# A change to a kernel

A Trainium2 kernel in Tile. Each change is traced through the code before it is run; then its result is given, and at the end why.

## The kernel

This version passes the check below.

~~~python
import math
from contextlib import ExitStack
import concourse.bass as bass
import concourse.tile as tile
from concourse import mybir
from concourse.bass import ts
from concourse.masks import make_identity
from concourse._compat import with_exitstack
F32 = mybir.dt.float32
U32 = mybir.dt.uint32
U8 = mybir.dt.uint8
AF = mybir.ActivationFunctionType
ALU = mybir.AluOpType
AX = mybir.AxisListType
P = 128
EPS = 1e-5
NEG = 1e30
SCALING = 2.0
@with_exitstack
def kernel_body(
    ctx: ExitStack,
    tc: tile.TileContext,
    x: bass.AP,
    mem: bass.AP,
    mask: bass.AP,
    w_t: bass.AP,
    ar_t: bass.AP,
    lb: bass.AP,
    out: bass.AP,
):
    nc = tc.nc
    B, S, D = x.shape
    M = mem.shape[1]
    O = w_t.shape[1]
    ER = lb.shape[0]
    E = ar_t.shape[1] - ER
    R = ER // E
    KD = D // P
    HB = 512
    NH = O // HB
    NT = B * S // P
    TPB = S // P
    QD = D // 4
    NB = 32
    xf = x.rearrange("b s d -> (b s) d")
    of = out.rearrange("b s d -> (b s) d")
    memf = mem.rearrange("b m d -> (b m) d")
    NP = NT // 2
    PPB = TPB // 2
    KH = KD // 2
    ON_PE = 2
    const = ctx.enter_context(tc.tile_pool(name="const", bufs=1))
    xpool = ctx.enter_context(tc.tile_pool(name="xpool", bufs=5))
    spool = ctx.enter_context(tc.tile_pool(name="spool", bufs=4))
    wide = ctx.enter_context(tc.tile_pool(name="wide", bufs=2))
    sums = ctx.enter_context(tc.tile_pool(name="sums", bufs=1))
    memp = ctx.enter_context(tc.tile_pool(name="memp", bufs=2))
    small = ctx.enter_context(tc.tile_pool(name="small", bufs=3))
    dram = ctx.enter_context(tc.tile_pool(name="dram", bufs=3, space=bass.MemoryType.DRAM))
    ps_at = ctx.enter_context(tc.tile_pool(name="ps_at", bufs=1, space=bass.MemoryType.PSUM))
    ps_rt = ctx.enter_context(tc.tile_pool(name="ps_rt", bufs=1, space=bass.MemoryType.PSUM))
    ps_ro = ctx.enter_context(tc.tile_pool(name="ps_ro", bufs=1, space=bass.MemoryType.PSUM))
    ps_po = ctx.enter_context(tc.tile_pool(name="ps_po", bufs=3, space=bass.MemoryType.PSUM))
    ps_ch = ctx.enter_context(tc.tile_pool(name="ps_ch", bufs=1, space=bass.MemoryType.PSUM))
    def load_blocked(dst, rows):
        v = rows.rearrange("(t i) d -> i t d", i=NB)
        for q in range(4):
            nc.sync.dma_start(
                out=dst[q * NB : (q + 1) * NB], in_=v[:, :, q * QD : (q + 1) * QD]
            )
    def transpose_blocked(dst, src):
        nc.vector.transpose(
            dst.rearrange("p k (t i) -> p t k i", i=NB),
            src.rearrange("p t (k i) -> p t k i", i=NB),
        )
    xts, xss = {}, {}
    def load_x(u: int):
        rows = xf[2 * u * P : (2 * u + 2) * P, :]
        xss[u] = []
        for r in range(2 if u >= ON_PE else 0):
            xs = spool.tile([P, 4, QD], F32, tag="xs", name=f"xs_{u}_{r}")
            load_blocked(xs, rows[r * P : (r + 1) * P, :])
            xss[u].append(xs)
        xt = xpool.tile([P, 2, D], F32, tag="xt", name=f"xt_{u}")
        v = rows.rearrange("(j p) d -> p j d", p=P)
        if u:
            nc.sync.dma_start(out=xt, in_=v)
        else:
            for r in range(2):
                nc.sync.dma_start(out=xt[:, r, :], in_=v[:, r, :])
        xts[u] = xt
    mems = {}
    def load_mem(b: int):
        m = memp.tile([2 * M, D], F32, tag="mem", name=f"mem_{b}")
        for h in range(2):
            nc.sync.dma_start(out=m[h * M : (h + 1) * M, :], in_=mem[b])
        mems[b] = m
    mask_u8 = const.tile([P, B * M], U8, name="mask_u8")
    nc.sync.dma_start(
        out=mask_u8, in_=mask.rearrange("b m -> (b m)").partition_broadcast(P)
    )
    load_mem(0)
    load_x(0)
    art_sb = const.tile([P, KD, ER + E], F32, name="art_sb")
    art_v = ar_t.rearrange("(q k i) c -> q i k c", q=4, i=NB)
    wt_v = w_t.rearrange("(q k i) o -> q i k o", q=4, i=NB)
    load_x(1)
    for q in range(4):
        nc.sync.dma_start(out=art_sb[q * NB : (q + 1) * NB, :, :], in_=art_v[q])
    blk = {}
    lb_sb = const.tile([ER, O], F32, name="lb_sb")
    for kh, oh in ((0, 0), (1, 0), (0, 1), (1, 1)):
        w = const.tile([P, KH, HB], F32, name=f"w{kh + 1}{oh + 1}")
        for q in range(4):
            nc.sync.dma_start(
                out=w[q * NB : (q + 1) * NB, :, :],
                in_=wt_v[q][:, kh * KH : (kh + 1) * KH, ts(oh, HB)],
            )
        blk[kh + 1, oh + 1] = w
        if (kh, oh) == (1, 0):
            nc.sync.dma_start(out=lb_sb, in_=lb)
    ident = const.tile([P, P], F32, name="ident")
    make_identity(nc, ident)
    eps_sb = const.tile([P, 2], F32, name="eps_sb")
    nc.gpsimd.memset(eps_sb[:, 0:1], EPS)
    nc.gpsimd.memset(eps_sb[:, 1:2], EPS * D)
    iota_e = const.tile([P, 2, E], F32, name="iota_e")
    for e in range(E):
        nc.gpsimd.memset(iota_e[:, :, e : e + 1], float(e))
    bias = const.tile([P, B, M], F32, name="bias")
    nc.vector.tensor_copy(bias.rearrange("p b m -> p (b m)"), mask_u8)
    valid = const.tile([P, B], F32, name="valid")
    nc.vector.tensor_reduce(valid, bias, AX.X, ALU.max)
    nc.vector.tensor_scalar(bias, bias, NEG, -NEG, ALU.mult, ALU.add)
    nc.vector.tensor_scalar(lb_sb, lb_sb, SCALING, None, ALU.mult)
    def row_stats(mv, src, name: str, parts: int = P):
        st = small.tile([P, D // HB, 6], F32, tag="st", name=f"st_{name}", bufs=4)
        for c in range(D // HB):
            nc.vector.bn_stats(st[:parts, c, :], src[:, ts(c, HB)])
        nc.vector.bn_aggr(mv, st[:parts])
    def layernorm_stats(u: int, name: str, by: float):
        mv = small.tile([P, 2, 2], F32, tag="mv_" + name, name=f"mv_{name}{u}")
        for r in range(2):
            row_stats(mv[:, r, :], xts[u][:, r, :], f"{name}{u}_{r}")
        std = small.tile([P, 2, 1], F32, tag="std_" + name, name=f"std_{name}{u}")
        e = eps_sb[:, 0:1] if by == 1 else eps_sb[:, 1:2]
        nc.scalar.activation(std, mv[:, :, 1:2], AF.Sqrt, bias=e, scale=float(by))
        rstd = small.tile([P, 2, 1], F32, tag="rstd_" + name, name=f"rstd_{name}{u}")
        nc.vector.reciprocal(rstd, std)
        return mv, rstd
    mem_ts = {}
    def transpose_pe(dst, src, name: str):
        for c in range(KD // 4):
            tr = ps_po.tile([P, 4, P], F32, tag="po", name=f"tr_{name}_{c}")
            for i in range(4):
                nc.tensor.transpose(tr[:, i, :], src[:, ts(4 * c + i, P)], ident)
            nc.scalar.copy(dst[:, 4 * c : 4 * c + 4, :], tr)
    def blocked(src):
        return src.rearrange("p (q k i) -> p k q i", q=4, i=NB)
    def prepare_mem(b: int):
        m = mems[b]
        mv = small.tile([P, 2], F32, tag="mv_mem", name=f"mv_mem_{b}")
        row_stats(mv[:M], m[:M], f"mem_{b}", M)
        for chunks in (True, False) if b == 0 else (True,):
            mc = wide.tile([P, D], F32, tag="xT", name=f"memc_{b}_{chunks}")
            nc.vector.tensor_scalar(
                mc[:M].rearrange("p (k q i) -> p k q i", q=4, i=NB) if chunks else mc[:M],
                blocked(m[:M]) if chunks else m[:M],
                mv[:M, 0:1],
                None,
                ALU.subtract,
            )
            mt = memp.tile([P, KD, M], F32, tag="memT", name=f"memT_{b}_{chunks}")
            tr = ps_at.tile([P, KD, M], F32, tag="at", name=f"trm_{b}_{chunks}")
            for k in range(KD):
                nc.tensor.transpose(tr[:, k, :], mc[:M, ts(k, P)], ident[:M, :M])
            nc.scalar.copy(mt, tr)
            mem_ts[b, chunks] = mt
        nc.gpsimd.tensor_scalar(m, m, valid[:, b : b + 1], None, ALU.mult)
    x_ts, scs, sts, ps, pts, mvs, hds, hss = {}, {}, {}, {}, {}, {}, {}, {}
    def att_turn(u: int):
        x_ts[u] = []
        for r in range(2):
            t = wide.tile([P, KD, P], F32, tag="xT", name=f"xT_{u}_{r}")
            if u < ON_PE:
                transpose_pe(t, xts[u][:, r, :], f"x{u}_{r}")
            else:
                transpose_blocked(t, xss[u][r])
            x_ts[u].append(t)
        sts[u] = layernorm_stats(u, "att", D)[1]
    def att_scores(u: int):
        mt = mem_ts[u // PPB, u >= ON_PE]
        sct = ps_at.tile([2 * M, P], F32, tag="at", name=f"sct_{u}")
        for k in range(KD):
            for r in range(2):
                nc.tensor.matmul(
                    sct[r * M : (r + 1) * M, :],
                    mt[:, k, :],
                    x_ts[u][r][:, k, :],
                    start=(k == 0),
                    stop=(k == KD - 1),
                )
        scs[u] = small.tile([2 * M, P], F32, tag="tp", name=f"scts_{u}")
        nc.scalar.copy(scs[u], sct)
    def att_softmax(u: int):
        b, rstd = u // PPB, sts.pop(u)
        sc = ps_at.tile([P, 2, M], F32, tag="at", name=f"sc_{u}")
        nc.tensor.transpose(sc.rearrange("p j m -> p (j m)"), scs.pop(u), ident)
        s = small.tile([P, 2, M], F32, tag="s", name=f"s_{u}")
        for r in range(2):
            nc.vector.scalar_tensor_tensor(
                s[:, r, :], sc[:, r, :], rstd[:, r, :], bias[:, b, :], ALU.mult, ALU.add
            )
        mx = small.tile([P, 2], F32, tag="mx", name=f"mx_{u}")
        nc.vector.tensor_reduce(mx, s, AX.X, ALU.max, negate=True)
        den = small.tile([P, 2], F32, tag="den", name=f"den_{u}")
        for r in range(2):
            nc.scalar.activation(
                s[:, r, :], s[:, r, :], AF.Exp, bias=mx[:, r : r + 1],
                accum_out=den[:, r : r + 1],
            )
        rden = small.tile([P, 2], F32, tag="rden", name=f"rden_{u}")
        nc.vector.reciprocal(rden, den)
        nc.vector.tensor_tensor(s, s, rden.unsqueeze(2).to_broadcast([P, 2, M]), ALU.mult)
        ps[u] = s
    def att_turn_p(u: int):
        ptp = ps_at.tile([2 * M, P], F32, tag="at", name=f"ptp_{u}")
        nc.tensor.transpose(ptp, ps.pop(u).rearrange("p j m -> p (j m)"), ident)
        pts[u] = small.tile([2 * M, P], F32, tag="tp", name=f"pt_{u}")
        nc.scalar.copy(pts[u], ptp)
    def att_readout(u: int, c: int):
        m = mems[u // PPB]
        ro = ps_ro.tile([P, 2, HB], F32, tag="ro", name=f"ro_{u}_{c}")
        for r in range(2):
            rows = slice(r * M, (r + 1) * M)
            nc.tensor.matmul(
                ro[:, r, :], pts[u][rows, :], m[rows, ts(c, HB)], start=True, stop=True
            )
        xc = xts[u][:, :, ts(c, HB)]
        nc.vector.tensor_tensor(xc, ro, xc, ALU.add)
    def att_norm(u: int):
        xt = xts[u]
        mv, rstd = layernorm_stats(u, "ffn", 1)
        hss[u] = []
        if u >= ON_PE:
            hds[u] = dram.tile([2 * P, D], F32, tag="hd", name=f"hd_{u}")
        for r in range(2):
            h = wide.tile([P, D], F32, tag="h", name=f"h_{u}_{r}")
            nc.vector.tensor_scalar(
                h.rearrange("p (k q i) -> p k q i", q=4, i=NB) if u < ON_PE else h,
                blocked(xt[:, r, :]) if u < ON_PE else xt[:, r, :],
                mv[:, r, 0:1],
                rstd[:, r, :],
                ALU.subtract,
                ALU.mult,
            )
            if u < ON_PE:
                hss[u].append(h)
            else:
                nc.sync.dma_start(out=hds[u][r * P : (r + 1) * P, :], in_=h)
    hts, axls, wes, axwts, sms = {}, {}, {}, {}, {}
    def rt_load(u: int):
        for r in range(2 if u >= ON_PE else 0):
            hsw = wide.tile([P, D], F32, tag="hs", name=f"hs_{u}_{r}")
            hs = hsw.rearrange("p (t c) -> p t c", t=4)
            load_blocked(hs, hds[u][r * P : (r + 1) * P, :])
            hss[u].append(hs)
    def rt_turn(u: int):
        hts[u] = []
        for r in range(2):
            h_t = wide.tile([P, KD, P], F32, tag="hT", name=f"hT_{u}_{r}", bufs=6)
            if u < ON_PE:
                transpose_pe(h_t, hss[u][r], f"h{u}_{r}")
            else:
                transpose_blocked(h_t, hss[u][r])
            hts[u].append(h_t)
    def rt_low_rank(u: int):
        axls[u] = small.tile([P, 2, ER + E], F32, tag="axl", name=f"axl_{u}")
        pa = ps_rt.tile([P, 2, ER + E], F32, tag="rt", name=f"pa_{u}")
        for r in range(2):
            for k in range(KD):
                nc.tensor.matmul(
                    pa[:, r, :], hts[u][r][:, k, :], art_sb[:, k, :],
                    start=(k == 0), stop=(k == KD - 1),
                )
        nc.scalar.copy(axls[u], pa)
    def rt_top(u: int):
        axl = axls[u]
        top = small.tile([P, 2, 8], F32, tag="top", name=f"top_{u}")
        idx = small.tile([P, 2, 8], U32, tag="idx", name=f"idx_{u}")
        for r in range(2):
            lg = axl[:, r, ER : ER + E]
            nc.vector.max(top[:, r, :], lg)
            nc.vector.max_index(idx[:, r, :], top[:, r, :], lg)
        idf = small.tile([P, 2, 2], F32, tag="idf", name=f"idf_{u}")
        nc.vector.tensor_copy(idf, idx[:, :, 0:2])
        dl = small.tile([P, 2, 1], F32, tag="dl", name=f"dl_{u}")
        nc.vector.tensor_tensor(dl, top[:, :, 1:2], top[:, :, 0:1], ALU.subtract)
        e2 = small.tile([P, 2, 1], F32, tag="e2", name=f"e2_{u}")
        nc.scalar.activation(e2, dl, AF.Exp)
        w1 = small.tile([P, 2, 1], F32, tag="w1", name=f"w1_{u}")
        nc.vector.tensor_scalar(w1, e2, 1.0, None, ALU.add)
        nc.vector.reciprocal(w1, w1)
        w2 = small.tile([P, 2, 1], F32, tag="w2", name=f"w2_{u}")
        nc.vector.tensor_tensor(w2, w1, e2, ALU.mult)
        we = small.tile([P, 2, E], F32, tag="we", name=f"we_{u}")
        we2 = small.tile([P, 2, E], F32, tag="we2", name=f"we2_{u}")
        for t, i, w in ((we, 0, w1), (we2, 1, w2)):
            nc.vector.tensor_tensor(
                t, iota_e, idf[:, :, i : i + 1].to_broadcast([P, 2, E]), ALU.is_equal
            )
            nc.vector.tensor_tensor(t, t, w.to_broadcast([P, 2, E]), ALU.mult)
        nc.vector.tensor_tensor(we, we, we2, ALU.add)
        for r in range(2):
            ax_e = axl[:, r, :ER].rearrange("p (e r) -> p e r", r=R)
            nc.vector.tensor_tensor(
                ax_e, ax_e, we[:, r, :].unsqueeze(2).to_broadcast([P, E, R]), ALU.mult
            )
    def rt_turn_low_rank(u: int):
        axl = axls.pop(u)
        trw = ps_rt.tile([ER, 2, P], F32, tag="rt", name=f"trw_{u}")
        for r in range(2):
            nc.tensor.transpose(trw[:, r, :], axl[:, r, :ER], ident)
        axwts[u] = small.tile([ER, 2, P], F32, tag="axwt", name=f"axwt_{u}")
        nc.scalar.copy(axwts[u], trw)
    def rt_sums(u: int):
        a11, a12 = hts[u][0][:, :KH, :], hts[u][0][:, KH:, :]
        a21, a22 = hts[u][1][:, :KH, :], hts[u][1][:, KH:, :]
        s1, s2, s3, s4 = [
            sums.tile([P, KH, P], F32, tag=f"s{i}", name=f"s{i}_{u}") for i in range(1, 5)
        ]
        for o, x1, x2, op in (
            (s1, a21, a22, ALU.add),
            (s2, s1, a11, ALU.subtract),
            (s3, a11, a21, ALU.subtract),
            (s4, a12, s2, ALU.subtract),
        ):
            nc.vector.tensor_tensor(o, x1, x2, op)
        sms[u] = s1, s2, s3, s4
    def stage(u: int):
        xt, axwt = xts[u], axwts.pop(u)
        top_t, bot_t = hts.pop(u)
        a11, a12, a22 = top_t[:, :KH, :], top_t[:, KH:, :], bot_t[:, KH:, :]
        s1, s2, s3, s4 = sms.pop(u)
        rows = of[2 * u * P : (2 * u + 2) * P, :]
        rt, at = u + 1 < NP, u + 2 < NP
        def block(bank, a, w, start: bool):
            for k in range(KH):
                nc.tensor.matmul(
                    bank, a[:, k, :], w[:, k, :], start=(start and k == 0),
                    stop=(k == KH - 1), skip_group_check=True,
                )
        def lora(bank, r: int, c: int):
            nc.tensor.matmul(
                bank, axwt[:, r, :], lb_sb[:, ts(c, HB)], start=False, stop=True,
                skip_group_check=True,
            )
        def add(bank, r: int, c: int):
            xc = xt[:, r, ts(c, HB)]
            nc.vector.tensor_tensor(xc, bank, xc, ALU.add)
        def bank_of(i: int):
            return ps_po.tile([P, HB], F32, tag="po", name=f"po_{u}_{i}")
        if rt:
            rt_load(u + 1)
        if u + 3 < NP:
            load_x(u + 3)
            b = (u + 3) // PPB
            if b not in mems:
                load_mem(b)
        if at:
            att_scores(u + 2)
        chain = ps_ch.tile([P, HB], F32, tag="ch", name=f"ch_{u}")
        block(chain, a11, w11, True)
        add(chain, 0, 0)
        if at:
            att_softmax(u + 2)
        if rt:
            rt_turn(u + 1)
        b2 = bank_of(2)
        block(b2, a12, w21, True)
        lora(b2, 0, 0)
        add(b2, 0, 0)
        block(chain, s2, t2, False)
        add(chain, 0, 1)
        if at:
            att_turn_p(u + 2)
        b5 = bank_of(5)
        block(b5, s1, t1, True)
        add(b5, 1, 1)
        if at:
            att_readout(u + 2, 0)
        if rt:
            rt_low_rank(u + 1)
        block(chain, s3, t3, False)
        add(chain, 1, 0)
        if at:
            att_readout(u + 2, 1)
        if rt:
            rt_top(u + 1)
        block(b5, s4, w22, False)
        lora(b5, 0, 1)
        add(b5, 0, 1)
        nc.sync.dma_start(out=rows[:P, :], in_=xt[:, 0, :])
        lora(chain, 1, 1)
        add(chain, 1, 1)
        if at:
            att_norm(u + 2)
        if rt:
            rt_turn_low_rank(u + 1)
            rt_sums(u + 1)
        b4 = bank_of(4)
        block(b4, a22, t4, True)
        lora(b4, 1, 0)
        add(b4, 1, 0)
        nc.sync.dma_start(out=rows[P:, :], in_=xt[:, 1, :])
        if u + 3 < NP:
            b = (u + 3) // PPB
            if (b, True) not in mem_ts:
                prepare_mem(b)
            att_turn(u + 3)
    def attention(u: int):
        att_scores(u)
        att_softmax(u)
        att_turn_p(u)
        for c in range(D // HB):
            att_readout(u, c)
        att_norm(u)
    prepare_mem(0)
    att_turn(0)
    attention(0)
    rt_turn(0)
    rt_low_rank(0)
    rt_top(0)
    rt_turn_low_rank(0)
    rt_sums(0)
    w11, w21, w22, w12 = blk[1, 1], blk[2, 1], blk[2, 2], blk[1, 2]
    t2, t3, t4 = [const.tile([P, KH, HB], F32, name=f"t{i}") for i in (2, 3, 4)]
    t1 = w12
    for o, x1, x2, op in (
        (t3, w22, w12, ALU.subtract),
        (t2, t3, w11, ALU.add),
        (t1, w12, w11, ALU.subtract),
        (t4, w21, t2, ALU.subtract),
    ):
        for k in range(KH):
            nc.vector.tensor_tensor(o[:, k, :], x1[:, k, :], x2[:, k, :], op)
    att_turn(1)
    attention(1)
    load_x(2)
    att_turn(2)
    for u in range(NP):
        stage(u)
_OUT_SHAPE = (8, 1024, 1024)
def kernel(**inputs):
    import numpy as _np
    import concourse.bacc as _bacc
    import concourse.tile as _tile
    from concourse import mybir as _mybir
    from concourse.bass_utils import run_bass_kernel_spmd as _run
    lora_a = _np.asarray(inputs["L0_ffn_lora_A"])
    lora_b = _np.asarray(inputs["L0_ffn_lora_B"])
    n_e, n_r, d_in = lora_a.shape
    router = _np.asarray(inputs["L0_ffn_router_w"])
    laid_out = {
        "x": _np.asarray(inputs["x"]),
        "ctx": _np.asarray(inputs["ctx_2048"]),
        "mask": _np.asarray(inputs["mask_BxS2_bk0"]),
        "w_t": _np.asarray(inputs["L0_ffn_weight"]).T,
        "ar_t": _np.concatenate([lora_a.reshape(n_e * n_r, d_in), router], axis=0).T,
        "lb": lora_b.transpose(0, 2, 1).reshape(n_e * n_r, lora_b.shape[1]),
    }
    nc = _bacc.Bacc("TRN2", target_bir_lowering=False, num_devices=1)
    arrays, args = {}, []
    for name, a in laid_out.items():
        a = _np.ascontiguousarray(a)
        arrays[f"in_{name}_dram"] = a
        args.append(
            nc.dram_tensor(
                f"in_{name}_dram", a.shape, _mybir.dt.from_np(a.dtype), kind="ExternalInput"
            ).ap()
        )
    args.append(
        nc.dram_tensor("out_0_dram", _OUT_SHAPE, _mybir.dt.float32, kind="ExternalOutput").ap()
    )
    with _tile.TileContext(nc) as tc:
        kernel_body(tc, *args)
    r = _run(nc, [arrays], core_ids=[0])
    return r.results[0]["out_0_dram"]
~~~

## The check

Each version is built for the chip and then run in the instruction-level simulator with its race detector on. The run must end, and the outputs must be finite and agree with the reference within bounds. A version can fail by a data race, a semaphore race, a deadlock, NaN or inf, wrong values, a read of memory that it has not written, or a refusal by the build. The simulator fills memory that was never written with NaN and refuses most reads of bytes that still belong to an earlier tile. Tile gives a tile its slot at its first write; tiles of one tag take their slots in the order in which the code first writes them, while other ready work may be reordered; a deadlock over slots is found when the kernel is built.

## Change 1, to the kernel above

~~~diff
--- before.py
+++ after.py
@@ -48,7 +48,7 @@
     NP = NT // 2
     PPB = TPB // 2
     KH = KD // 2
-    ON_PE = 2
+    ON_PE = 1
     const = ctx.enter_context(tc.tile_pool(name="const", bufs=1))
     xpool = ctx.enter_context(tc.tile_pool(name="xpool", bufs=5))
     spool = ctx.enter_context(tc.tile_pool(name="spool", bufs=4))
@@ -58,9 +58,8 @@
     small = ctx.enter_context(tc.tile_pool(name="small", bufs=3))
     dram = ctx.enter_context(tc.tile_pool(name="dram", bufs=3, space=bass.MemoryType.DRAM))
     ps_at = ctx.enter_context(tc.tile_pool(name="ps_at", bufs=1, space=bass.MemoryType.PSUM))
-    ps_rt = ctx.enter_context(tc.tile_pool(name="ps_rt", bufs=1, space=bass.MemoryType.PSUM))
     ps_ro = ctx.enter_context(tc.tile_pool(name="ps_ro", bufs=1, space=bass.MemoryType.PSUM))
-    ps_po = ctx.enter_context(tc.tile_pool(name="ps_po", bufs=3, space=bass.MemoryType.PSUM))
+    ps_po = ctx.enter_context(tc.tile_pool(name="ps_po", bufs=2, space=bass.MemoryType.PSUM))
     ps_ch = ctx.enter_context(tc.tile_pool(name="ps_ch", bufs=1, space=bass.MemoryType.PSUM))
     def load_blocked(dst, rows):
         v = rows.rearrange("(t i) d -> i t d", i=NB)
@@ -90,26 +89,16 @@
                 nc.sync.dma_start(out=xt[:, r, :], in_=v[:, r, :])
         xts[u] = xt
     mems = {}
-    def load_mem(b: int):
-        m = memp.tile([2 * M, D], F32, tag="mem", name=f"mem_{b}")
-        for h in range(2):
-            nc.sync.dma_start(out=m[h * M : (h + 1) * M, :], in_=mem[b])
-        mems[b] = m
-    mask_u8 = const.tile([P, B * M], U8, name="mask_u8")
-    nc.sync.dma_start(
-        out=mask_u8, in_=mask.rearrange("b m -> (b m)").partition_broadcast(P)
-    )
-    load_mem(0)
-    load_x(0)
+    def load_mem(b: int, halves=(0, 1)):
+        if b not in mems:
+            mems[b] = memp.tile([2 * M, D], F32, tag="mem", name=f"mem_{b}")
+        for h in halves:
+            nc.sync.dma_start(out=mems[b][h * M : (h + 1) * M, :], in_=mem[b])
     art_sb = const.tile([P, KD, ER + E], F32, name="art_sb")
     art_v = ar_t.rearrange("(q k i) c -> q i k c", q=4, i=NB)
     wt_v = w_t.rearrange("(q k i) o -> q i k o", q=4, i=NB)
-    load_x(1)
-    for q in range(4):
-        nc.sync.dma_start(out=art_sb[q * NB : (q + 1) * NB, :, :], in_=art_v[q])
     blk = {}
-    lb_sb = const.tile([ER, O], F32, name="lb_sb")
-    for kh, oh in ((0, 0), (1, 0), (0, 1), (1, 1)):
+    def load_w(kh: int, oh: int):
         w = const.tile([P, KH, HB], F32, name=f"w{kh + 1}{oh + 1}")
         for q in range(4):
             nc.sync.dma_start(
@@ -117,8 +106,22 @@
                 in_=wt_v[q][:, kh * KH : (kh + 1) * KH, ts(oh, HB)],
             )
         blk[kh + 1, oh + 1] = w
-        if (kh, oh) == (1, 0):
-            nc.sync.dma_start(out=lb_sb, in_=lb)
+    load_x(0)
+    load_mem(0, (0,))
+    mask_u8 = const.tile([P, B * M], U8, name="mask_u8")
+    nc.sync.dma_start(
+        out=mask_u8, in_=mask.rearrange("b m -> (b m)").partition_broadcast(P)
+    )
+    load_mem(0, (1,))
+    for q in range(4):
+        nc.sync.dma_start(out=art_sb[q * NB : (q + 1) * NB, :, :], in_=art_v[q])
+    load_w(0, 0)
+    load_x(1)
+    load_w(1, 0)
+    load_w(0, 1)
+    load_w(1, 1)
+    lb_sb = const.tile([ER, O], F32, name="lb_sb")
+    nc.sync.dma_start(out=lb_sb, in_=lb)
     ident = const.tile([P, P], F32, name="ident")
     make_identity(nc, ident)
     eps_sb = const.tile([P, 2], F32, name="eps_sb")
@@ -157,26 +160,43 @@
             nc.scalar.copy(dst[:, 4 * c : 4 * c + 4, :], tr)
     def blocked(src):
         return src.rearrange("p (q k i) -> p k q i", q=4, i=NB)
-    def prepare_mem(b: int):
+    mcs = {}
+    def centre_mem(b: int, chunks: bool):
         m = mems[b]
-        mv = small.tile([P, 2], F32, tag="mv_mem", name=f"mv_mem_{b}")
-        row_stats(mv[:M], m[:M], f"mem_{b}", M)
-        for chunks in (True, False) if b == 0 else (True,):
-            mc = wide.tile([P, D], F32, tag="xT", name=f"memc_{b}_{chunks}")
-            nc.vector.tensor_scalar(
-                mc[:M].rearrange("p (k q i) -> p k q i", q=4, i=NB) if chunks else mc[:M],
-                blocked(m[:M]) if chunks else m[:M],
-                mv[:M, 0:1],
-                None,
-                ALU.subtract,
-            )
-            mt = memp.tile([P, KD, M], F32, tag="memT", name=f"memT_{b}_{chunks}")
-            tr = ps_at.tile([P, KD, M], F32, tag="at", name=f"trm_{b}_{chunks}")
-            for k in range(KD):
-                nc.tensor.transpose(tr[:, k, :], mc[:M, ts(k, P)], ident[:M, :M])
-            nc.scalar.copy(mt, tr)
-            mem_ts[b, chunks] = mt
-        nc.gpsimd.tensor_scalar(m, m, valid[:, b : b + 1], None, ALU.mult)
+        if (b, "mv") not in mcs:
+            mv = small.tile([P, 2], F32, tag="mv_mem", name=f"mv_mem_{b}")
+            row_stats(mv[:M], m[:M], f"mem_{b}", M)
+            mcs[b, "mv"] = mv
+        mc = wide.tile([P, D], F32, tag="hs", name=f"memc_{b}_{chunks}")
+        nc.vector.tensor_scalar(
+            mc[:M].rearrange("p (k q i) -> p k q i", q=4, i=NB) if chunks else mc[:M],
+            blocked(m[:M]) if chunks else m[:M],
+            mcs[b, "mv"][:M, 0:1],
+            None,
+            ALU.subtract,
+        )
+        return mc
+    def void_mem(b: int):
+        nc.scalar.activation(mems[b], mems[b], AF.Identity, scale=valid[:, b : b + 1])
+    def turn_mem_pe(b: int, chunks: bool):
+        mc = centre_mem(b, chunks)
+        mt = memp.tile([P, KD, M], F32, tag="memT", name=f"memT_{b}_{chunks}")
+        tr = ps_at.tile([P, KD, M], F32, tag="at", name=f"trm_{b}_{chunks}")
+        for k in range(KD):
+            nc.tensor.transpose(tr[:, k, :], mc[:M, ts(k, P)], ident[:M, :M])
+        nc.scalar.copy(mt, tr)
+        mem_ts[b, chunks] = mt
+    def send_mem(b: int):
+        mc = centre_mem(b, False)
+        mcs[b] = dram.tile([M, D], F32, tag="md", name=f"md_{b}", bufs=2)
+        nc.sync.dma_start(out=mcs[b], in_=mc[:M])
+        void_mem(b)
+    def turn_mem(b: int):
+        ms = memp.tile([P, M // NB, QD], F32, tag="ms", name=f"ms_{b}", bufs=1)
+        load_blocked(ms, mcs[b])
+        mt = memp.tile([P, KD, M], F32, tag="memT", name=f"memT_{b}_True")
+        transpose_blocked(mt, ms)
+        mem_ts[b, True] = mt
     x_ts, scs, sts, ps, pts, mvs, hds, hss = {}, {}, {}, {}, {}, {}, {}, {}
     def att_turn(u: int):
         x_ts[u] = []
@@ -228,16 +248,18 @@
         nc.tensor.transpose(ptp, ps.pop(u).rearrange("p j m -> p (j m)"), ident)
         pts[u] = small.tile([2 * M, P], F32, tag="tp", name=f"pt_{u}")
         nc.scalar.copy(pts[u], ptp)
-    def att_readout(u: int, c: int):
+    def att_readout(u: int):
         m = mems[u // PPB]
-        ro = ps_ro.tile([P, 2, HB], F32, tag="ro", name=f"ro_{u}_{c}")
-        for r in range(2):
-            rows = slice(r * M, (r + 1) * M)
-            nc.tensor.matmul(
-                ro[:, r, :], pts[u][rows, :], m[rows, ts(c, HB)], start=True, stop=True
-            )
-        xc = xts[u][:, :, ts(c, HB)]
-        nc.vector.tensor_tensor(xc, ro, xc, ALU.add)
+        ro = ps_ro.tile([P, NH, 2, HB], F32, tag="ro", name=f"ro_{u}")
+        for c in range(NH):
+            for r in range(2):
+                rows = slice(r * M, (r + 1) * M)
+                nc.tensor.matmul(
+                    ro[:, c, r, :], pts[u][rows, :], m[rows, ts(c, HB)], start=True, stop=True
+                )
+        for c in range(NH):
+            xc = xts[u][:, :, ts(c, HB)]
+            nc.vector.tensor_tensor(xc, ro[:, c], xc, ALU.add)
     def att_norm(u: int):
         xt = xts[u]
         mv, rstd = layernorm_stats(u, "ffn", 1)
@@ -276,7 +298,7 @@
             hts[u].append(h_t)
     def rt_low_rank(u: int):
         axls[u] = small.tile([P, 2, ER + E], F32, tag="axl", name=f"axl_{u}")
-        pa = ps_rt.tile([P, 2, ER + E], F32, tag="rt", name=f"pa_{u}")
+        pa = ps_at.tile([P, 2, ER + E], F32, tag="at", name=f"pa_{u}")
         for r in range(2):
             for k in range(KD):
                 nc.tensor.matmul(
@@ -318,7 +340,7 @@
             )
     def rt_turn_low_rank(u: int):
         axl = axls.pop(u)
-        trw = ps_rt.tile([ER, 2, P], F32, tag="rt", name=f"trw_{u}")
+        trw = ps_at.tile([ER, 2, P], F32, tag="at", name=f"trw_{u}")
         for r in range(2):
             nc.tensor.transpose(trw[:, r, :], axl[:, r, :ER], ident)
         axwts[u] = small.tile([ER, 2, P], F32, tag="axwt", name=f"axwt_{u}")
@@ -364,9 +386,8 @@
             rt_load(u + 1)
         if u + 3 < NP:
             load_x(u + 3)
-            b = (u + 3) // PPB
-            if b not in mems:
-                load_mem(b)
+        if (u + 4) % PPB == 0 and u + 4 < NP:
+            load_mem((u + 4) // PPB)
         if at:
             att_scores(u + 2)
         chain = ps_ch.tile([P, HB], F32, tag="ch", name=f"ch_{u}")
@@ -388,13 +409,15 @@
         block(b5, s1, t1, True)
         add(b5, 1, 1)
         if at:
-            att_readout(u + 2, 0)
+            att_readout(u + 2)
         if rt:
             rt_low_rank(u + 1)
         block(chain, s3, t3, False)
         add(chain, 1, 0)
-        if at:
-            att_readout(u + 2, 1)
+        if (u + 4) % PPB == 0 and u + 4 < NP:
+            send_mem((u + 4) // PPB)
+        if (u + 3) % PPB == 0 and u + 3 < NP:
+            turn_mem((u + 3) // PPB)
         if rt:
             rt_top(u + 1)
         block(b5, s4, w22, False)
@@ -403,6 +426,8 @@
         nc.sync.dma_start(out=rows[:P, :], in_=xt[:, 0, :])
         lora(chain, 1, 1)
         add(chain, 1, 1)
+        if u == NP - 1:
+            nc.sync.dma_start(out=rows[P:, HB:], in_=xt[:, 1, HB:])
         if at:
             att_norm(u + 2)
         if rt:
@@ -412,27 +437,29 @@
         block(b4, a22, t4, True)
         lora(b4, 1, 0)
         add(b4, 1, 0)
-        nc.sync.dma_start(out=rows[P:, :], in_=xt[:, 1, :])
+        nc.sync.dma_start(
+            out=rows[P:, :HB] if u == NP - 1 else rows[P:, :],
+            in_=xt[:, 1, :HB] if u == NP - 1 else xt[:, 1, :],
+        )
         if u + 3 < NP:
-            b = (u + 3) // PPB
-            if (b, True) not in mem_ts:
-                prepare_mem(b)
             att_turn(u + 3)
     def attention(u: int):
         att_scores(u)
         att_softmax(u)
         att_turn_p(u)
-        for c in range(D // HB):
-            att_readout(u, c)
+        att_readout(u)
         att_norm(u)
-    prepare_mem(0)
     att_turn(0)
+    turn_mem_pe(0, False)
+    void_mem(0)
     attention(0)
     rt_turn(0)
+    rt_sums(0)
     rt_low_rank(0)
     rt_top(0)
     rt_turn_low_rank(0)
-    rt_sums(0)
+    turn_mem_pe(0, True)
+    att_turn(1)
     w11, w21, w22, w12 = blk[1, 1], blk[2, 1], blk[2, 2], blk[1, 2]
     t2, t3, t4 = [const.tile([P, KH, HB], F32, name=f"t{i}") for i in (2, 3, 4)]
     t1 = w12
@@ -444,7 +471,6 @@
     ):
         for k in range(KH):
             nc.vector.tensor_tensor(o[:, k, :], x1[:, k, :], x2[:, k, :], op)
-    att_turn(1)
     attention(1)
     load_x(2)
     att_turn(2)
~~~

### Trace

Step 1. The diff in order.
- `ON_PE = 1`: pair 1 now takes the blocked DVE route (tags xs, hd, hs).
- `ps_rt` goes and `ps_po` drops to 2 slots.
- `load_mem` gains `halves` and creates its tile once. The initial loads are reordered, and `lb_sb` is loaded last.
- `prepare_mem` splits into `centre_mem` (tag hs), `void_mem` (ScalarE), `turn_mem_pe`, `send_mem` (DRAM tag md) and `turn_mem` (tag ms, tag memT).
- `att_readout` uses one tile `[P, NH, 2, HB]`.
- `pa` and `trw` move to tag at.
- Stage schedule: load and send of a batch's memory fall at new values of u.
- The last stage's second store is split in two.
- Prologue order changes: `rt_sums(0)`, `att_turn(1)` and the memory turns move.

Step 2. Sizes. `x` is 8x1024x1024, so NP=32, PPB=4, KD=8, KH=4, NH=2. The transpose of `scs` `[2*M, P]` against a 128-row `ident` fixes M=64.

Step 3. PSUM banks. at: `[P,8,64]` fp32 is 2048 bytes, one bank. ro: 2*2*512*4 = 8192 bytes, four banks. po: two. ch: one. The total is eight, which fits exactly. `pa` and `trw` (2*128*4 = 1024 bytes) each fitted one bank under the pool of one-bank tiles, since the old total of 1+1+2+3+1 left no second bank for rt.

Step 4. Can the single at slot deadlock? The stage order is sct, sc, ptp, pa, trw. sct ends at `nc.scalar.copy(scs[u], sct)`, sc at the two scalar_tensor_tensor reads, ptp at its copy, pa at `nc.scalar.copy(axls[u], pa)`, trw at its copy. Each last read precedes the next tile's first write in the code and needs nothing from a later tile. In the prologue, trm_0_False is copied out before sct_0, and trm_0_True follows trw_0. There is no cycle.

Step 5. po with two slots. No `transpose_pe` runs inside a stage, because u+1 < 1 never holds. b2 is added out before b5 is written; b5 stays open while b2's slot is free; b4 takes that slot, and b5's last read, `add(b5, 0, 1)`, precedes b4. The next b2 finds b5's slot free. At most two are live.

Step 6. `att_readout`. Each `ro[:, c, r, :]` is exactly one 2 KiB bank, so the r=0 and r=1 matmuls, which come from different row tiles (partitions 0-63 and 64-127), never share a bank. The Trainium skill's PSUM page warns against two row tiles in one bank; separate banks avoid it. The adds read `ro[:, c]` as `[P,2,512]`, one PSUM input plus one SBUF input, which is legal.

Step 7. Does pair 1 have its data everywhere? `load_x(1)` fills xss[1], as 1 >= ON_PE. `att_norm(1)` creates hds[1] and sends h plain. `rt_load(1)` runs at the top of stage 0 and `rt_turn(1)` transposes blocks. `att_scores(1)` asks for `mem_ts[0, True]`, written by `turn_mem_pe(0, True)` before `attention(1)`. Pair 0 asks for `mem_ts[0, False]`, written before `attention(0)`. All present. xs slots: pairs 1 and 2 take four, and pair 3 waits for `att_turn(1)`, which is already emitted.

Step 8. `void_mem(0)` now runs before `centre_mem(0, True)`, which uses a mean cached from the unscaled rows. Does that corrupt the scores? If valid is 1, the memory is unchanged. If valid is 0, the whole mask row is 0 and bias is -1e30 for each entry; the scores stay finite and are absorbed, so softmax is uniform either way, and the readout multiplies zero rows. The result is the same.

Step 9. `nc.scalar.activation(mems[b], mems[b], AF.Identity, scale=valid[:, b : b + 1])`: the ScalarE page of the Trainium skill allows a per-partition pointer scale. valid covers all 128 partitions, and both halves of the memory are loaded. The in-place access is element by element on identical patterns.

Step 10. Trips of the memory schedule.
- u=0: `load_mem(1)`, then `send_mem(1)`.
- u=1: `turn_mem(1)`. `att_scores(4)` comes at u=2.
- u=4: `load_mem(2)` needs mem_0's slot, last read by `att_readout(3)` at u=1.
- u=5: memT_2 needs memT_0_True, last read by `att_scores(3)` at u=1.
- u=24: load and send of b=7; u=25: turn; `att_scores(28)` at u=26.
- u=28: u+4=32 is refused.

memT_1_True at u=1 replaces memT_0_False, done at `att_scores(0)`. Each batch 1 to 7 is loaded, sent and turned once.

Step 11. Layout of the DRAM route. `load_blocked` gives ms[32q+i, t, c] = mc[32t+i, 256q+c], with t=0,1 matching `M // NB`=2. The block transpose gives mt[32q+a, k, 32t+b] = mc[32t+b, 256q+32k+a]. x through the same helper has d = 256q+32k+a, so the contraction indices agree. For batch 0, the chunked form writes column (k q i) from (q k i), the same mapping. The DRAM write and read go through a pool tile, so Tile orders them as for hd.

Step 12. Tag hs. memc_0_False and memc_0_True end at their PE transposes. At stage u, hs_{u+1}_0 and _1 are read by `rt_turn`, before `send_mem` takes a slot; memc ends at its DMA out, and the next `rt_load` reuses it. Two slots are enough.

Step 13. SBUF, since ms adds 2048 bytes. xpool 40960, spool 16384, wide 12*4096 = 49152, sums 8192, memp 14336: 129024. const without art_sb: about 64640. art_sb is 32*(ER+E); for ER=128, E=8 that is 4352. small is about 11872 with those sizes. The sum is near 209900 against about 208 KiB. ER cannot exceed 128, being a partition count. E is not printed, and only a much larger E would exceed the limit.

Step 14. The last stage. `rows[P:, HB:]` is sent after `add(chain, 1, 1)`, the last write to that half; b4 touches only (1,0), and `rows[P:, :HB]` follows it. The two stores cover the row block without overlap.

Step 15. Early loads. lb_sb is filled before the tensor_scalar that scales it. `rt_sums(0)` reads hts[0], set in `rt_turn(0)`. `att_turn(1)` writes sts[1] before `attention(1)` pops it; the xT slots are free after `att_scores(0)`.

Step 16. Weighing. No fault is found. The riskiest new access is the centring of batch 0 after its scaling, closed by `mcs[b, "mv"]` together with the fully masked bias. The remaining doubt is the unprinted E in the SBUF total. The forecast is a pass.

Verdict before the run: it passes the check (chance of passing: 88 in 100).

### Result

The version passed the check.

## Why change 1 passed

A near version deadlocked:

~~~text
DeadlockException: Deadlock detected!
Tile memc_0_False_204 (needed by I-205, InstTensorScalarPtr from kernel.py::171) is waiting for a slot of tag 'xT' of pool 'wide' (bufs=2); all of that tag's slots are held by xT_0_0_160, xT_0_1_173.
Tile xs_3_0_513 (needed by I-514, InstDMACopy from kernel.py::67) is waiting for a slot of tag 'xs' of pool 'spool' (bufs=4); all of that tag's slots are held by xs_1_0_108, xs_1_1_113, xs_2_0_474, xs_2_1_479.
Tile xt_5_963 (needed by I-964, InstDMACopy from kernel.py::86) is waiting for a slot of tag 'xt' of pool 'xpool' (bufs=5); all of that tag's slots are held by xt_0_91, xt_1_118, xt_2_484, xt_3_523, xt_4_746.
[cut]
~~~

From that version to this one:

~~~diff
--- before.py
+++ after.py
@@ -168,5 +168,5 @@
             row_stats(mv[:M], m[:M], f"mem_{b}", M)
             mcs[b, "mv"] = mv
-        mc = wide.tile([P, D], F32, tag="xT", name=f"memc_{b}_{chunks}")
+        mc = wide.tile([P, D], F32, tag="hs", name=f"memc_{b}_{chunks}")
         nc.vector.tensor_scalar(
             mc[:M].rearrange("p (k q i) -> p k q i", q=4, i=NB) if chunks else mc[:M],
~~~

The fragile place is the slot of `mc` in the reordered prologue. `att_turn(0)` now writes both tiles of tag `xT` (two slots in `wide`) before `turn_mem_pe(0, False)` centres the memory. `xT_0_0` and `xT_0_1` are last read in `att_scores(0)`. That step also reads `mem_ts[0, False]`, which exists only after `mc` has been written, transposed and copied.

With `mc` on `xT`, the wait closes on itself: `mc` needs a slot that `att_scores(0)` frees, and `att_scores(0)` needs `mc`. The near version's message prints this: memc_0_False_204 waits on `xT`, held by xT_0_0_160 and xT_0_1_173. The waits on `xs` and `xt` are likely consequences, since `att_turn(1)` and the stages come later.

`tag="hs"` breaks the cycle. Pair 0 is on the PE route, so `rt_load` writes nothing there for it, and `memc_0_False` finds a free slot. It ends at its PE transposes, as does `memc_0_True`; later ones end at the DMA to DRAM.

The deciding rule is the given one that a slot is taken at first write, in code order per tag; the message shows it applied. The starting kernel used `xT` too, protected by `prepare_mem(0)` standing before `att_turn(0)`.

On a chip. No chip run of this version is shown, and a pass in the simulator leaves that open.

The trace in hindsight. The forecast was right. Step 12 decided it: memory tiles on `hs` end at their transposes or DMA out, and two slots suffice. It did not say why `xT` would fail there, although step 15 noted that those slots free only "after `att_scores(0)`".

On recount, one figure is wrong: step 3 gives `pa` the 1024 bytes of `trw`, but `pa` is `[P, 2, ER + E]`, which is 1088 bytes with ER=128 and E=8. It still fits one bank, so the conclusion stands. The eight banks of step 3, the trips of step 10 and the sum near 209900 of step 13 hold, given ER=128 and E=8. Those two values are assumed, not printed; the pass settles that the build's space sufficed. The step 8 claim about fully masked batches follows from the code; whether the run's mask held such a batch is not shown.

To carry over. When a prologue is reordered so that one tag's tiles are filled before a step that their reader also needs, check that this step does not take its own slot from the same full tag.
